# A change to a kernel

A Trainium2 kernel in raw Bass. Each change is traced through the code before it is run; then its result is given, and at the end why.

## The inputs

From the reference program:

~~~python
kernel_name = 'mk_conv_seq_d4_conv_nchw64_r4_9de1a8'
~~~

The reference program's inputs, by name, type and shape:

~~~text
x: float32 [8, 16, 64, 64]
L0_conv_ln_w: float32 [16]
L0_conv_ln_b: float32 [16]
L0_conv_w01: float32 [16, 1, 1, 7]
L0_conv_b01: float32 [16]
L0_conv_w11: float32 [16, 1, 1, 11]
L0_conv_b11: float32 [16]
L0_conv_w21: float32 [16, 1, 1, 21]
L0_conv_b21: float32 [16]
L0_conv_w02: float32 [16, 1, 7, 1]
L0_conv_b02: float32 [16]
L0_conv_w12: float32 [16, 1, 11, 1]
L0_conv_b12: float32 [16]
L0_conv_w22: float32 [16, 1, 21, 1]
L0_conv_b22: float32 [16]
L0_conv_proj_w: float32 [16, 16]
L0_conv_proj_b: float32 [16]
L1_conv_gauss_kernel: float32 [9, 9]
L1_conv_w1: float32 [16, 32]
L1_conv_b1: float32 [32]
L1_conv_w2: float32 [32, 1]
L1_conv_b2: float32 [1]
L2_conv_shift1: float32 [1, 16, 1, 1]
L2_conv_shift2: float32 [1, 16, 1, 1]
L2_conv_weight: float32 [16, 16, 3, 3]
L2_conv_w1: float32 [1, 16, 1, 1]
L2_conv_gamma: float32 [16]
L2_conv_beta: float32 [16]
L2_conv_running_mean: float32 [16]
L2_conv_running_var: float32 [16]
L3_conv_gauss_kernel: float32 [9, 9]
L3_conv_w1: float32 [16, 32]
L3_conv_b1: float32 [32]
L3_conv_w2: float32 [32, 1]
L3_conv_b2: float32 [1]
~~~

## The kernel

This version passes the check below. Parts that the changes do not touch are left out, as marked.

~~~python
from contextlib import ExitStack
import numpy as np
import concourse.bass as bass
from concourse import mybir
F32 = mybir.dt.float32
ALU = mybir.AluOpType
ACT = mybir.ActivationFunctionType
P = 128
B, C, H, W = 8, 16, 64, 64
HEADS = 8
CP = C // HEADS
PIX = H * W
BANK = 512
ROWS = BANK // W
# ... lines 15 to 21 stand in the diff
R = KG // 2
BLK = 8
PADDED = H + 2 * R
CB = W // BLK
RB = H // BLK
QC = 2 * BLK
HIDDEN = 32
HALF = B // 2
# ... lines 30 to 33 left out
VECS = ["ln_w", "ln_b", "proj_b", "shift1", "shift2", "gamma", "beta", "mean", "var", "w1",
        "g1_b1", "g1_b2", "g3_b1", "g3_b2"]
VEC = {name: i for i, name in enumerate(VECS)}
def spread(ap, shape):
    return ap.broadcast_to(list(shape))
def build(nc, d, out):
    keep = ExitStack()
    with keep:
        def sb(stack, name, shape):
            return stack.enter_context(nc.sbuf_tensor(name, shape, F32))
        def sem(name):
            return keep.enter_context(nc.semaphore(name))
        ident = sb(keep, "ident", [P, P])
        vec = sb(keep, "vec", [P, len(VECS)])
# ... lines 48 to 50 left out
        ps = keep.enter_context(nc.psum_tensor("ps", [P, 8, BANK], F32))
        zeroed = sem("zeroed")
        with ExitStack() as l0:
            x0 = sb(l0, "x0", [P, PIX])
            xrow = sb(l0, "xrow", [P, HEADS, B, H])
            xcol = sb(l0, "xcol", [P, HEADS, B, W])
            toep = sb(l0, "toep", [P, 2, HEADS, W])
            ptab = sb(l0, "ptab", [P, HEADS, HEADS, CP])
            beta = sb(l0, "beta_o", [P, 2, HEADS])
            projblk = sb(l0, "projblk", [P, P])
            const_in = sem("const_in")
            with ExitStack() as ln:
                l0_norm(nc, sem, lambda n, s: sb(ln, n, s), d, ident, vec, ones, pad_a, pad_b, ps, x0,
                        xrow, xcol, toep, ptab, beta, projblk, const_in, zeroed)
            attn = sb(l0, "attn", [P, B, HEADS, H])
            with ExitStack() as hd:
                l0_heads(nc, sem, lambda n, s: sb(hd, n, s), ident, ones, ps,
                         xrow, xcol, toep, ptab, beta, attn)
            with ExitStack() as fin:
                l0_out(nc, sem, lambda n, s: sb(fin, n, s), ident, vec, ps, x0, attn, projblk, pad_a)
        with ExitStack() as g:
            blur(nc, sem, lambda n, s: sb(g, "g1_" + n, s), "g1", d, ident, vec, ps, pad_a, pad_a, None)
        with ExitStack() as c:
            binconv(nc, sem, lambda n, s: sb(c, n, s), d, vec, ps, pad_a, pad_b)
        with ExitStack() as g:
            blur(nc, sem, lambda n, s: sb(g, "g3_" + n, s), "g3", d, ident, vec, ps, pad_b, None, out)
def l0_norm(nc, sem, sb, d, ident, vec, ones, pad_a, pad_b, ps, x0, xrow, xcol, toep, ptab, beta,
# ... lines 78 to 85 stand in the diff
    xc = sb("xc", [P, PIX])
    sq = sb("sq", [P, PIX])
    var = sb("var", [P, PXT * B])
    std = sb("std", [P, PXT * B])
# ... lines 90 to 102 stand in the diff
    rstd_ready = sem("rstd_ready")
    rstd_wide = [sem(f"rstd_wide{cp}") for cp in range(CP)]
    rstd_spread = sem("rstd_spread")
    scaled = sem("scaled")
    normed = sem("normed")
# ... lines 108 to 149 stand in the diff
            mm.then_inc(bias_mm, 1)
            pe.wait_ge(squared, CHUNKS)
            pe.wait_ge(xc_copied, CHUNKS)
            for t in range(PXT):
# ... lines 154 to 160 stand in the diff
                    for cp in range(CP):
                        pe.wait_ge(rstd_wide[cp], t // 4 + 1)
                tr = pe.transpose(ps[:, t // 4, P * (t % 4):P * (t % 4) + P],
                                  wide[:, t].rearrange("p c b n -> p (c b n)"), ident[:])
                if t % 4 == 3:
                    tr.then_inc(rstd_spread, 1)
            for g in range(CHUNKS):
                pe.wait_ge(normed, g + 1)
                for hh in range(ROWS):
                    h = ROWS * g + hh
                    for cp in range(CP):
                        mm = pe.matmul(ps[64 * cp:64 * cp + 64, g, 64 * hh:64 * hh + 64],
                                       sq[:, W * h:W * h + W], ident[:, 64 * cp:64 * cp + 64],
                                       start=True, stop=True)
                mm.then_inc(turned, 1)
            cols = sq[:].rearrange("p (h w) -> p w h", w=W)
            for g in range(CHUNKS):
# ... lines 178 to 181 left out
                for ww in range(ROWS):
                    w = ROWS * g + ww
                    for cp in range(CP):
                        mm = pe.matmul(ps[64 * cp:64 * cp + 64, g, 64 * ww:64 * ww + 64],
                                       cols[:, w, :], ident[:, 64 * cp:64 * cp + 64],
                                       start=True, stop=True)
                mm.then_inc(turned, 1)
        def turned_out(lay, g):
            return lay[:].rearrange("p n b h -> p h b n")[:, ROWS * g:ROWS * g + ROWS]
        def turned_in(g):
            return ps[:, g, :].rearrange("p (h b n) -> p h b n", h=ROWS, b=B)
        def widen(copy, j, cp):
            tiles = slice(4 * j, 4 * j + 4)
            copy(wide[:, tiles, cp], spread(rstd[:, tiles, :].unsqueeze(3), [P, 4, B, HEADS]))\
# ... lines 196 to 201 stand in the diff
            act.wait_ge(eps_added, 1)
            act.activation(std[:], var[:], ACT.Sqrt).then_inc(rooted, 1)
            act.wait_ge(rstd_ready, 1)
            for j in range(CHUNKS):
                widen(act.copy, j, 1)
            for j in range(CHUNKS):
                act.wait_ge(scaled, j + 1)
                act.activation(sq[:, j * BANK:(j + 1) * BANK], xc[:, j * BANK:(j + 1) * BANK],
                               ACT.Identity, bias=vec[:, VEC["ln_b"]:VEC["ln_b"] + 1],
                               scale=vec[:, VEC["ln_w"]:VEC["ln_w"] + 1]).then_inc(normed, 1)
            for lay, base in ((xrow, 0), (xcol, CHUNKS)):
                for g in range(1, CHUNKS, 2):
                    act.wait_ge(turned, base + g + 1)
                    act.copy(turned_out(lay, g), turned_in(g)).then_inc(evac_s, 1)
        @block.vector
        def _(dve):
# ... lines 218 to 227 stand in the diff
                    src = ps[64 * cp:64 * cp + 64, 4, C * t:C * t + C].rearrange("p (n c) -> p c n", c=CP)
                    dve.tensor_copy(beta[64 * cp:64 * cp + 64, t, :], src[:, cp, :]).then_inc(bias_read, 1)
            dve.wait_ge(var_mm, 1)
            dve.tensor_scalar(var[:], ps[:, 7, 0:PXT * B], LN_EPS, None, ALU.add).then_inc(eps_added, 1)
            dve.wait_ge(rooted, 1)
# ... lines 233 to 244 left out
def l0_heads(nc, sem, sb, ident, ones, ps, xrow, xcol, toep, ptab, beta, attn):
    wts = [sb(f"wts{t}", [P, HEADS, CP, W]) for t in range(2)]
    o1r = [sb(f"o1r{s}", [P, B, H]) for s in range(2)]
    o2c = [sb(f"o2c{s}", [P, B, W]) for s in range(2)]
    o1c = sb("o1c", [P, B, W])
# ... lines 250 to 282 left out
    def wait_apart(eng, semaphore, value):
        eng.wait_ge(semaphore, value)
        eng.nop(nofuse=True)
    def conv(pe, m, k):
# ... lines 287 to 292 left out
        mm = pe.matmul(ps[:, t, :], wts[t][:, n].rearrange("p c w -> p (c w)"),
                       src[:, n].rearrange("p b h -> p (b h)"), start=(n == 0), stop=(n == HEADS - 1))
        if n == HEADS - 1:
            mm.then_inc(conv_mm, 1)
    def turn(pe, a, s):
        if not (isinstance(a, int) and a == 0):
            pe.wait_ge(exped, 2 * a)
        wait_apart(pe, conv_out, 2 * a + 2)
        for first in range(2):
            for b in range(B):
                for i, (src, bank) in enumerate(((o1r[s], 2), (o2c[s], 3))):
                    lo, hi = QUAD[first ^ i]
                    mm = pe.matmul(ps[lo:hi, bank, 64 * b:64 * b + 64], src[lo:hi, b, :],
                                   ident[lo:hi, lo:hi], start=True, stop=True)
                    if first == 1 and b == B - 1:
                        mm.then_inc(tr_mm, 1)
    def square_sums(pe, a):
        if not (isinstance(a, int) and a == 0):
            pe.wait_ge(prob, 2 * a)
        for t in range(4):
            pe.wait_ge(sq_ready, 4 * a + t + 1)
            for k in range(4):
                mm = pe.matmul(ps[:, 4, 4 * t + k:4 * t + k + 1], sqs[:, t, P * k:P * k + P],
                               ones[:], start=True, stop=True)
        mm.then_inc(nsq_mm, 1)
    def spread_norms(pe, a):
# ... lines 319 to 321 left out
        for t in range(4):
            for k in range(4):
                tr = pe.transpose(ps[:, 4 + t, P * k:P * k + P],
                                  spread(rn[:, 4 * t + k:4 * t + k + 1], [P, P]), ident[:])
            tr.then_inc(rn_spread, 1)
    def scores(pe, a):
        for t, (q, k) in enumerate(((q1, k1), (q2, k2))):
# ... lines 329 to 332 left out
            for b in range(B):
                for lo, hi in QUAD:
                    mm = pe.matmul(ps[lo:hi, 2 + t, 64 * b:64 * b + 64], k[:, b, :], q[:, b, :],
                                   start=True, stop=True)
            mm.then_inc(score_mm, 1)
    def z_sums(pe, a):
        pe.wait_ge(exped, 2 * a + 2)
        for t in range(2):
            for k in range(4):
                mm = pe.matmul(ps[:, 2, 4 * t + k:4 * t + k + 1],
                               e[t][0:64, 2 * k:2 * k + 2, :].rearrange("p b i -> p (b i)"),
                               ones[0:64, :], start=True, stop=True)
        mm.then_inc(z_mm, 1)
    def spread_z(pe, a):
        pe.wait_ge(rz_ready, a + 1)
        for t in range(2):
            for k in range(4):
                tr = pe.transpose(ps[:, 4 + t, P * k:P * k + P],
                                  spread(rz[:, 4 * t + k:4 * t + k + 1], [P, P]), ident[:])
            tr.then_inc(rz_spread, 1)
    def outputs(pe, a):
        wait_apart(pe, prob, 2 * a + 2)
        for first in range(2):
            for b0 in range(B // 2):
                steps = []
                for i, (b, bank) in enumerate(((b0, 7), (b0 + 4, 6))):
                    lo, hi = QUAD[first ^ i]
                    o = ps[lo:hi, bank, 64 * b0:64 * b0 + 64]
                    steps.append([(o, o1c[lo:hi, b, :], e[0][lo:hi, b, :]),
                                  (o, e[1][lo:hi, b, :], o2r[lo:hi, b, :]),
                                  (o, q2[lo:hi, b, :], ident[lo:hi, lo:hi])])
                for k in range(3):
                    for st in steps:
                        mm = pe.matmul(*st[k], start=(k == 0), stop=(k == 2))
        mm.then_inc(av_mm, 1)
    def pe_head(pe, m, s, conv_on, attn_on):
        a = m - 1
        k = 0
        def some(n):
            nonlocal k
            if conv_on:
# ... lines 374 to 383 stand in the diff
            some(n)
    def act_head(act, m, s, conv_on, attn_on):
        a = m - 1
        def square(t, src):
            act.activation(sqs[:, t, :], src[:].rearrange("p b h -> p (b h)"), ACT.Square).then_inc(sq_ready, 1)
        def conv_evac(t):
            act.wait_ge(conv_mm, 2 * m + t + 1)
            dst = (o1r, o2c)[t][s]
            if not (isinstance(m, int) and m < 2):
                act.wait_ge(tr_mm, 2 * (m - 1))
            act.activation(dst[:].rearrange("p b h -> p (b h)"), ps[:, t, :], ACT.Identity,
                           bias=beta[:, t, bass.ds(m, 1)], scale=1.0).then_inc(conv_out, 1)
        if attn_on:
            act.wait_ge(tr_mm, 2 * a + 2)
            if not (isinstance(a, int) and a == 0):
# ... lines 399 to 402 left out
            if not (isinstance(a, int) and a == 0):
# ... lines 404 to 421 left out
    def dve_head(dve, a, s):
        first = isinstance(a, int) and a == 0
# ... lines 424 to 445 left out
        for i, bank in enumerate((7, 6)):
            ins = dve.tensor_tensor(attn[:, 4 * i:4 * i + 4, bass.ds(a, 1), :].rearrange("p b o h -> p b (o h)"),
                                    ps[:, bank, 0:256].rearrange("p (b h) -> p b h", b=4),
                                    q1[:, 4 * i:4 * i + 4, :], ALU.add)
        ins.then_inc(attn_out, 1)
    def pool_weights(pool, m, t):
        if not (isinstance(m, int) and m == 0):
            wait_apart(pool, conv_mm, 2 * (m - 1) + t + 1)
        shape = [P, HEADS, CP, W]
        pool.tensor_tensor(wts[t][:], spread(toep[:, t].unsqueeze(2), shape),
                           spread(ptab[:, :, bass.ds(m, 1), :].rearrange("p n o c -> p n (o c)").unsqueeze(3), shape),
# ... lines 457 to 470 stand in the diff
        def _(pe):
            pe_head(pe, 0, 0, True, False)
            pe_head(pe, 1, 1, True, True)
            with pe.Fori(0, 3) as i:
                for p in range(2):
                    pe_head(pe, 2 * i + 2 + p, p, True, True)
            pe_head(pe, HEADS, 0, False, True)
        @block.scalar
        def _(act):
            act_head(act, 0, 0, True, False)
            act_head(act, 1, 1, True, True)
            with act.Fori(0, 3) as i:
                for p in range(2):
                    act_head(act, 2 * i + 2 + p, p, True, True)
            act_head(act, HEADS, 0, False, True)
        @block.vector
        def _(dve):
            dve_head(dve, 0, 0)
            with dve.Fori(0, 3) as i:
                for p in range(2):
                    dve_head(dve, 2 * i + 1 + p, 1 - p)
            dve_head(dve, HEADS - 1, 1)
# ... lines 493 to 504 left out
def l0_out(nc, sem, sb, ident, vec, ps, x0, attn, projblk, pad):
# ... lines 506 to 514 left out
    def copied(eng, g):
        eng.wait_ge(copied_v if g % 2 == 0 else copied_s, g // 2 + 1)
    with nc.Block() as block:
        @block.tensor
        def _(pe):
# ... lines 520 to 523 left out
            for g in range(CHUNKS):
                for hh in range(ROWS):
                    for cp in range(CP):
                        mm = pe.matmul(ps[64 * cp:64 * cp + 64, g, W * hh:W * hh + W],
                                       planes[:, ROWS * g + hh], ident[:, 64 * cp:64 * cp + 64],
                                       start=True, stop=True)
                mm.then_inc(turned, 1)
# ... lines 531 to 539 left out
        def _(dve):
            pb = vec[:, VEC["proj_b"]:VEC["proj_b"] + 1]
            dve.tensor_tensor(bias2[:], pb, pb, ALU.add).then_inc(bias2_ready, 1)
            dve.wait_ge(bias2_ready, 1)
            def add(g):
                dve.wait_ge(projected, g + 1)
                dve.scalar_tensor_tensor(
# ... lines 547 to 549 left out
                    op0=ALU.add, op1=ALU.add).then_inc(added, 1)
# ... lines 551 to 558 left out
def blur(nc, sem_, sb, tag, d, ident, vec, ps, pad, normed_to, out):
    def sem(name):
        return sem_(f"{tag}_{name}")
# ... lines 562 to 585 left out
    xt_out = sem("xt_out")
# ... lines 587 to 589 left out
    small = sem("small")
# ... lines 591 to 605 left out
    O_BANK, NT_BANK, XT_BANK, MLP_BANK = 4, 5, 6, 7
    def is0(r):
        return isinstance(r, int) and r == 0
    def pe_hidden(pe, r, i):
# ... lines 610 to 615 stand in the diff
        pe.matmul(ps[:, MLP_BANK, :], w1[:, i, :], pad[:, rows, R:R + W],
                  start=True, stop=True).then_inc(hid_mm, 1)
    def pe_ks(pe, r):
        pe.wait_ge(hid_out, 2 * r + 2)
        for k in range(4):
            for i in range(2):
                px = hid[i][:, 2 * k:2 * k + 2].rearrange("p t r c -> p (t r c)")
                mm = pe.matmul(ps[:, MLP_BANK, B * k + HALF * i:B * k + HALF * i + HALF], px, w2[:],
# ... lines 624 to 636 stand in the diff
        if u == 0:
            pe.wait_ge(small, 4 * r + 4)
        if not (is0(r) and u < 4):
            pe.wait_ge(logit, 8 * r + u - 3)
        for k in range(4):
            tr = pe.transpose(ps[:, u % 4, P * k:P * k + P], spread(scl[s][:, k, u:u + 1], [P, P]),
                              ident[:])
        tr.then_inc(scl_spread, 1)
    def pe_blur(pe, r, s, i, part):
        if part == 0:
            pe.wait_ge(weight, 8 * r + 4 * i + 4)
            pe.wait_ge(xt_out, 2 * r + 4)
            if not (is0(r) and i == 0):
                pe.wait_ge(num_out, 2 * r + i)
        for cb in range(4 * part, 4 * part + 4):
            for t in range(2):
                for j in range(HALF):
                    b = HALF * i + j
                    mm = pe.matmul(ps[32 * j:32 * j + 32, O_BANK, 64 * cb:64 * cb + 64],
                                   xt[(s + t) % 2][:, cb, b, :], wgt[b][:, t, cb, :],
                                   start=(t == 0), stop=(t == 1))
        if part == 1:
            mm.then_inc(blurred, 1)
    def pe_turn(pe, r, i):
        pe.wait_ge(num_out, 2 * r + i + 1)
        if i == 1:
            pe.wait_ge(mixed, 2 * r + 1)
        elif not is0(r):
            pe.wait_ge(enhanced, r)
        for k in range(4):
            tr = pe.transpose(ps[:, NT_BANK, P * k:P * k + P], num[i][:, P * k:P * k + P], ident[:])
        tr.then_inc(num_turned, 1)
    def pe_low(pe, r):
        pe.wait_ge(mixed, 2 * r + 2)
        for k in range(4):
# ... lines 672 to 709 stand in the diff
            act.wait_ge(ks_mm, r)
        act.activation(hid[i][:].rearrange("p k r c -> p r k c"),
                       ps[:, MLP_BANK, :].rearrange("p (r k c) -> p r k c", r=BLK, k=CB), ACT.Relu,
                       bias=vec[:, VEC[tag + "_b1"]:VEC[tag + "_b1"] + 1], scale=1.0).then_inc(hid_out, 1)
    def act_xt(act, g, s, k):
        act.wait_ge(xt_mm, 2 * g + k + 1)
# ... lines 716 to 722 stand in the diff
        act.activation(w, w, ACT.Exp).then_inc(weight, 1)
    def act_num(act, r, i):
        act.wait_ge(blurred, 2 * r + i + 1)
# ... lines 726 to 748 stand in the diff
            dve.wait_ge(ks_mm, r + 1)
            dve.tensor_scalar(sm[0][:], ps[:, MLP_BANK, 0:4 * B], vec[:, VEC[tag + "_b2"]:VEC[tag + "_b2"] + 1],
                              0.0, ALU.add, ALU.max).then_inc(small, 1)
            return
        dve.wait_ge(small, 4 * r + k)
        if k == 1:
            dve.tensor_scalar(sm[1][:], sm[0][:], 20.0, 1.0, ALU.mult, ALU.add).then_inc(small, 1)
        if k == 2:
            dve.tensor_tensor(sm[2][:], sm[1][:], sm[1][:], ALU.mult).then_inc(small, 1)
        if k == 3:
            dve.reciprocal(flat, sm[2][:]).then_inc(small, 1)
    def dve_logit(dve, r, u):
        dve.wait_ge(scl_spread, 8 * r + u + 1)
        if not is0(r):
            dve.wait_ge(blurred, 2 * r + u // 4 - 1)
        shape = [P, 2, CB, BLK * BLK]
        s_in = ps[:, u % 4, :].rearrange("p (k m) -> p k m", k=CB).unsqueeze(1)
        dve.tensor_tensor(wgt[u][:], spread(gband[:].unsqueeze(2), shape), spread(s_in, shape),
                          ALU.mult).then_inc(logit, 1)
    def dve_mix(dve, r, i):
        nt = ps[:, NT_BANK, :].rearrange("p (k b m) -> p k b m", k=4, b=HALF)
        dve.wait_ge(num_turned, 2 * r + i + 1)
        dve.reciprocal(rz[:], nt[:, :, :, C]).then_inc(rz_ready, 1)
        dve.wait_ge(rz_ready, 2 * r + i + 1)
        if i == 0 and not is0(r):
            dve.wait_ge(low_mm, r)
        for cp in range(CP):
            ins = dve.tensor_tensor(mix[:, :, cp, HALF * i:HALF * i + HALF, :],
                                    nt[:, :, :, HEADS * cp:HEADS * cp + HEADS],
                                    spread(rz[:].unsqueeze(3), [P, 4, HALF, HEADS]), ALU.mult)
        ins.then_inc(mixed, 1)
    def dve_enhance(dve, r):
        dve.wait_ge(low_mm, r + 1)
        rows = pad[:, bass.ds(BLK * r + R, BLK), R:R + W].rearrange("p r (k c) -> p r k c", c=BLK)
        low = ps[:, NT_BANK, :].rearrange("p (k r c) -> p r k c", k=CB, r=BLK)
        dve.tensor_tensor(rows, rows, low, ALU.add).then_inc(enhanced, 1)
    def dve_stats(dve, r):
# ... lines 786 to 820 stand in the diff
            for t, name in ((w1, "w1"), (w2, "w2"), (gband, "gband")):
                sp.dma_start(t[:], d[f"{tag}_{name}"]).then_inc(loaded, 16)
            sp.dma_start(gmask[:], d["gmask"]).then_inc(loaded, 16)
            sp.dma_start(perm[:], d["perm"]).then_inc(loaded, 16)
            if out is not None:
                for j in range(4):
                    sp.wait_ge(finished, j + 1)
                    cols = slice(j * PIX // 4, (j + 1) * PIX // 4)
                    for cp in range(CP):
                        sp.dma_start(out[cp][:, cols], result[64 * cp:64 * cp + 64, cols]).then_inc(stored, 16)
                sp.wait_ge(stored, 16 * 4 * CP)
        @block.gpsimd
        def _(pool):
# ... lines 834 to 841 stand in the diff
                pool.memset(xt[s][:, :, :, C:2 * C], 0.0).then_inc(const_ready, 1)
            pool.wait_ge(const_ready, 2)
            for s in range(2):
                pool.memset(xt[s][:, :, :, C:C + 1], 1.0).then_inc(const_ready, 1)
            stage(1, 1)
            with pool.Fori(0, 3) as i:
                for p in range(2):
                    stage(2 * i + 2 + p, p)
            stage(RB, 0)
        @block.tensor
        def _(pe):
            pe.wait_ge(loaded, 80)
# ... lines 854 to 862 stand in the diff
            act_hidden(act, 0, 0)
# ... lines 864 to 869 stand in the diff
        @block.vector
        def _(dve):
            dve.wait_ge(loaded, 80)
            dve.scalar_tensor_tensor(out=gband[:].rearrange("p t m -> p (t m)"),
                                     in0=gband[:].rearrange("p t m -> p (t m)"), scalar=-4.5,
                                     in1=gmask[:].rearrange("p t m -> p (t m)"),
                                     op0=ALU.mult, op1=ALU.add).then_inc(band_ready, 1)
            for k in range(4):
                dve_small(dve, 0, 0, k)
            dve.wait_ge(band_ready, 1)
            rows_of(dve, dve_row)
            dve.wait_ge(stat, RB)
            dve.bn_aggr(mv[:], stats[:].rearrange("p r s -> p (r s)")).then_inc(tail, 1)
            dve.wait_ge(tail, 1)
            dve.tensor_scalar(std[:, 0:1], mv[:, 1:2], NORM_EPS, None, ALU.add).then_inc(tail, 1)
# ... lines 885 to 887 left out
            for j in range(4):
                rows = pad[:, R + 16 * j:R + 16 * j + 16, R:R + W]
                dst = rows if out is None else result[:, j * PIX // 4:(j + 1) * PIX // 4]\
                    .rearrange("p (h w) -> p h w", w=W)
                dve.tensor_scalar(dst, rows, mv[:, 0:1], rstd[:, 0:1], ALU.subtract, ALU.mult)\
                    .then_inc(finished, 1)
def binconv(nc, sem_, sb, d, vec, ps, pad, pad_to):
    def sem(name):
        return sem_("c_" + name)
    T = 9
# ... lines 898 to 910 left out
    prep = sem("prep")
# ... lines 912 to 919 left out
    def scale_rows(dve, dst, k):
        dve.wait_ge(prep, k)
        return dve.tensor_tensor(dst[:], wb[:], spread(w1row[:].unsqueeze(1), [P, T, P]), ALU.mult)
    with nc.Block() as block:
        @block.sync
        def _(sp):
            for t, name in ((raw, "c_weight"), (w1row, "c_w1row"), (onehot, "onehot"), (valid, "valid")):
                sp.dma_start(t[:], d[name]).then_inc(loaded, 16)
        @block.tensor
        def _(pe):
            pe.wait_ge(prep, 6)
            k = 0
            for i, w in enumerate((wb, wb1)):
                for t in range(T):
                    mm = pe.matmul(ps[0:T, 7, 0:P], sh[:, i, t, :], w[:, t, :],
                                   start=(k == 0), stop=(k == 2 * T - 1))
                    k += 1
            mm.then_inc(const_mm, 1)
            pe.wait_ge(const_out, 1)
            pe.wait_ge(prep, 8)
            for g in range(CHUNKS):
                bank = g % 4
# ... lines 942 to 950 left out
        def _(act):
            act.wait_ge(prep, 5)
            act.activation(bn[:, 1:2], bn[:, 0:1], ACT.Sqrt).then_inc(rooted, 1)
            act.wait_ge(prep, 12)
# ... lines 955 to 961 left out
        def _(dve):
            wf = wb[:].rearrange("p t m -> p (t m)")
            dve.wait_ge(loaded, 64)
            dve.tensor_scalar(pos[:], raw[:], 0.0, None, ALU.is_gt).then_inc(prep, 1)
            dve.wait_ge(prep, 1)
            dve.scalar_tensor_tensor(out=wf, in0=raw[:], scalar=0.0, in1=pos[:], op0=ALU.is_lt,
                                     op1=ALU.subtract).then_inc(prep, 1)
            dve.tensor_scalar(sh[:, 0], onehot[:], col("shift1"), -1.0, ALU.mult, ALU.mult).then_inc(prep, 1)
            dve.tensor_scalar(sh[:, 1], onehot[:], col("shift2"), -1.0, ALU.mult, ALU.mult).then_inc(prep, 1)
            dve.tensor_scalar(bn[:, 0:1], col("var"), NORM_EPS, None, ALU.add).then_inc(prep, 1)
            scale_rows(dve, wb1, 2).then_inc(prep, 1)
            dve.wait_ge(prep, 6)
            dve.tensor_tensor(wsum[:], wb[:], wb1[:], ALU.add).then_inc(prep, 1)
            dve.wait_ge(prep, 7)
            dve.tensor_scalar(wsum[:].rearrange("p t m -> p (t m)"), wsum[:].rearrange("p t m -> p (t m)"),
                              -1.0, None, ALU.mult).then_inc(prep, 1)
            dve.wait_ge(const_mm, 1)
            dve.tensor_copy(const[:], ps[0:T, 7, 0:P]).then_inc(const_out, 1)
            dve.wait_ge(rooted, 1)
            dve.reciprocal(bn[:, 0:1], bn[:, 1:2]).then_inc(prep, 1)
            dve.wait_ge(prep, 9)
            dve.tensor_tensor(bn[:, 2:3], bn[:, 0:1], col("gamma"), ALU.mult).then_inc(prep, 1)
            dve.wait_ge(prep, 10)
            dve.tensor_tensor(bn[:, 3:4], bn[:, 2:3], col("mean"), ALU.mult).then_inc(prep, 1)
            dve.wait_ge(prep, 11)
            dve.tensor_tensor(bn[:, 3:4], col("beta"), bn[:, 3:4], ALU.subtract).then_inc(prep, 1)
            for g in range(CHUNKS):
                dve.wait_ge(affine, g + 1)
                rows = lambda t: t[:, R + ROWS * g:R + ROWS * g + ROWS, R:R + W]
                dve.tensor_tensor(lin[g % 2][:], lin[g % 2][:], rows(pad), ALU.add).then_inc(resid, 1)
                dve.wait_ge(resid, g + 1)
                dve.tensor_scalar(rows(pad_to), lin[g % 2][:], 1.0, -1.0, ALU.min, ALU.max).then_inc(clipped, 1)
def shape_constants():
    ident = np.eye(P, dtype=np.float32)
    plane_b = (np.arange(P) // HEADS) % B
# ... lines 997 to 1008 stand in the diff
    v = (qj[:, None, None] - pc[None, None, :]) + 0 * u
    inside = (u >= 0) & (u < KG) & (v >= 0) & (v < KG)
    gmask = np.where(inside, 0.0, OFF_BAND).astype(np.float32)
    perm = np.eye(P, dtype=np.float32).reshape(P, CP, B, HEADS).transpose(0, 2, 1, 3).reshape(P, P)
    onehot = np.broadcast_to(np.eye(9, dtype=np.float32), (P, 9, 9)).copy()
    valid = np.zeros((9, H, W), np.float32)
# ... lines 1015 to 1021 stand in the diff
    part = np.arange(P)
    plane_cp, plane_b, plane_n = part // 64, (part // HEADS) % B, part % HEADS
    chan = CP * plane_n + plane_cp
    f = {k: np.asarray(x) for k, x in i.items()}
    a["x"] = f["x"]
    vec = np.zeros((P, len(VECS)), np.float32)
    for name, src in (("ln_w", "L0_conv_ln_w"), ("ln_b", "L0_conv_ln_b"), ("proj_b", "L0_conv_proj_b"),
# ... lines 1029 to 1032 left out
        vec[:, VEC[name]] = f[src].reshape(C)[chan]
    for tag, lay in (("g1", "L1_conv_"), ("g3", "L3_conv_")):
        vec[:, VEC[tag + "_b1"]] = f[lay + "b1"][part % HIDDEN]
        vec[:, VEC[tag + "_b2"]] = f[lay + "b2"][0]
        w1 = np.zeros((P, 2, HALF, HIDDEN), np.float32)
        w1[part, plane_b // HALF, plane_b % HALF] = f[lay + "w1"][chan]
        a[tag + "_w1"] = w1.reshape(P, 2, P)
        w2 = np.zeros((P, HALF), np.float32)
        w2[part, part // HIDDEN] = f[lay + "w2"][part % HIDDEN, 0]
        a[tag + "_w2"] = w2
        g = np.zeros((P, 2, BLK * BLK), np.float32)
# ... lines 1044 to 1051 stand in the diff
    pw = f["L0_conv_proj_w"]
    a["bias_rhs"] = np.concatenate([pw.T] * 3 + [f["L0_conv_proj_b"][None]])
    ptab = pw.reshape(HEADS, CP, HEADS, CP).transpose(3, 2, 0, 1)
    a["ptab"] = np.repeat(ptab, 64, axis=0)
    same = plane_b[:, None] == plane_b[None, :]
    ii, oo = np.nonzero(same)
    blk = np.zeros((P, P), np.float32)
    blk[ii, oo] = pw[chan[oo], chan[ii]]
    a["projblk"] = blk
    wt = f["L2_conv_weight"].reshape(C, C, 9)
    cw = np.zeros((P, 9, P), np.float32)
    cw[ii, :, oo] = wt[chan[oo], chan[ii]]
    a["c_weight"] = cw.reshape(P, 9 * P)
    a["c_w1row"] = np.repeat(f["L2_conv_w1"].reshape(1, C)[:, chan], P, axis=0)
    return {k: np.ascontiguousarray(x) for k, x in a.items()}
def kernel(**inputs):
# ... lines 1068 to 1072 left out
    out = nc.dram_tensor("out", (B, C, H, W), F32, kind="ExternalOutput").ap()
# ... lines 1074 to 1077 left out
~~~

## The check

Each version is built for the chip and then run in the instruction-level simulator with its race detector on. The run must end, and the outputs must be finite and agree with the reference within bounds. A version can fail by a data race, a semaphore race, a deadlock, NaN or inf, wrong values, a read of memory that it has not written, or a refusal by the build. The simulator fills memory that was never written with NaN and refuses most reads of bytes that still belong to an earlier tile.

## Change 1, to the kernel above

~~~diff
--- before.py
+++ after.py
@@ -15,7 +15,6 @@
 CHUNKS = PIX // BANK
 PXT = PIX // P
 KW = (21, 11, 7)
-TAPS = sum(KW)
 CENTRE = KW[0] // 2
 BAND = H + W - 1
 KG = 9
@@ -78,8 +77,7 @@
             projblk, const_in, zeroed):
     centre = sb("centre", [P, P])
     meansel = sb("meansel", [P, B])
-    shift_eye = sb("shift_eye", [TAPS, BAND])
-    taps = sb("taps", [TAPS, 2, CP, HEADS])
+    tpart = sb("tpart", [P, len(KW), 2, HEADS, W])
     nb = len(KW) * C + 1
     bias_lhs = sb("bias_lhs", [nb, 2])
     bias_rhs = sb("bias_rhs", [nb, C])
@@ -90,13 +88,14 @@
     rstd = sb("rstd", [P, PXT, B])
     wide = sb("wide", [P, PXT, CP, B, HEADS])
     x_in = [sem(f"x_in{j}") for j in range(4)]
+    centre_in = sem("centre_in")
     centred = sem("centred")
     xc_copied = sem("xc_copied")
     squared = sem("squared")
     bias_mm = sem("bias_mm")
     bias_read = sem("bias_read")
-    toep_mm = sem("toep_mm")
-    toep_read = sem("toep_read")
+    toep_in = sem("toep_in")
+    toep_sum = sem("toep_sum")
     var_mm = sem("var_mm")
     eps_added = sem("eps_added")
     rooted = sem("rooted")
@@ -108,42 +107,45 @@
     turned = sem("turned")
     evac_v = sem("evac_v")
     evac_s = sem("evac_s")
-    CONSTS = 11
+    CONSTS = 7
     with nc.Block() as block:
         @block.sync
         def _(sp):
             xv = d["x"].rearrange("b (n cp) h w -> cp b n (h w)", cp=CP)
-            sp.dma_start(centre[:], d["centre"]).then_inc(const_in, 16)
+            sp.dma_start(centre[:], d["centre"]).then_inc(centre_in, 16)
             for j in range(4):
                 cols = slice(j * PIX // 4, (j + 1) * PIX // 4)
                 for cp in range(CP):
                     sp.dma_start(x0[64 * cp:64 * cp + 64, cols],
                                  xv[cp].rearrange("b n f -> (b n) f")[:, cols]).then_inc(x_in[j], 16)
-            for t, name in ((ident, "ident"), (vec, "vec"), (meansel, "meansel"),
-                            (shift_eye, "shift_eye"), (taps, "taps"), (bias_lhs, "bias_lhs"),
-                            (bias_rhs, "bias_rhs"), (ptab, "ptab"), (projblk, "projblk")):
-                sp.dma_start(t[:], d[name]).then_inc(const_in, 16)
+            for t in range(2):
+                for k in range(len(KW)):
+                    for cp in range(CP):
+                        start = ((t * len(KW) + k) * C + cp) * BAND + W - 1
+                        windows = bass.AP(tensor=d["taps"].tensor, offset=start,
+                                          ap=[[-1, W], [CP * BAND, HEADS], [1, W]])
+                        sp.dma_start(tpart[64 * cp:64 * cp + 64, k, t], windows).then_inc(toep_in, 16)
         @block.gpsimd
         def _(pool):
             pool.memset(ones[:], 1.0).then_inc(zeroed, 1)
             pool.memset(pad_a[:], 0.0).then_inc(zeroed, 1)
             pool.memset(pad_b[:], 0.0).then_inc(zeroed, 1)
+            flat = lambda k: tpart[:, k].rearrange("p t n w -> p (t n w)")
+            pool.wait_ge(toep_in, 16 * 2 * len(KW) * CP)
+            pool.tensor_tensor(flat(0), flat(0), flat(1), ALU.add).then_inc(toep_sum, 1)
+            pool.wait_ge(toep_sum, 1)
+            pool.tensor_tensor(toep[:].rearrange("p t n w -> p (t n w)"), flat(0), flat(2), ALU.add)\
+                .then_inc(toep_sum, 1)
         @block.tensor
         def _(pe):
-            pe.wait_ge(const_in, 16 * (CONSTS - 1))
+            pe.wait_ge(centre_in, 16)
             for j in range(CHUNKS):
                 if j % 2 == 0:
                     pe.wait_ge(x_in[j // 2], 32)
                 pe.matmul(ps[:, j, :], centre[:], x0[:, j * BANK:(j + 1) * BANK],
                           start=True, stop=True).then_inc(centred, 1)
+            pe.wait_ge(const_in, 16 * CONSTS)
             pe.wait_ge(xc_copied, 5)
-            for t in range(2):
-                for w in range(W):
-                    s = W - 1 - w
-                    for cp in range(CP):
-                        mm = pe.matmul(ps[64 * cp:64 * cp + 64, t, HEADS * w:HEADS * w + HEADS],
-                                       shift_eye[:, s:s + W], taps[:, t, cp, :], start=True, stop=True)
-                mm.then_inc(toep_mm, 1)
             for t in range(2):
                 mm = pe.matmul(ps[:, 4, C * t:C * t + C], spread(bias_lhs[:, t:t + 1], [nb, P]),
                                bias_rhs[:], start=True, stop=True)
@@ -154,7 +156,6 @@
                 mm = pe.matmul(ps[:, 7, B * t:B * t + B], sq[:, P * t:P * t + P], meansel[:],
                                start=True, stop=True)
             mm.then_inc(var_mm, 1)
-            pe.wait_ge(toep_read, 2)
             pe.wait_ge(bias_read, 4)
             for t in range(PXT):
                 if t % 4 == 0:
@@ -196,6 +197,10 @@
                 .then_inc(rstd_wide[cp], 1)
         @block.scalar
         def _(act):
+            for t, name in ((meansel, "meansel"), (ident, "ident"), (vec, "vec"), (bias_lhs, "bias_lhs"),
+                            (bias_rhs, "bias_rhs"), (ptab, "ptab"), (projblk, "projblk")):
+                act.dma_start(t[:], d[name]).then_inc(const_in, 16)
+            act.wait_ge(const_in, 16 * CONSTS)
             for j in range(CHUNKS):
                 act.wait_ge(xc_copied, j + 1)
                 act.activation(sq[:, j * BANK:(j + 1) * BANK], xc[:, j * BANK:(j + 1) * BANK], ACT.Square).then_inc(squared, 1)
@@ -218,10 +223,6 @@
             for j in range(CHUNKS):
                 dve.wait_ge(centred, j + 1)
                 dve.tensor_copy(xc[:, j * BANK:(j + 1) * BANK], ps[:, j, :]).then_inc(xc_copied, 1)
-            for t in range(2):
-                dve.wait_ge(toep_mm, t + 1)
-                dve.tensor_copy(toep[:, t], ps[:, t, :].rearrange("p (w n) -> p n w", n=HEADS))\
-                    .then_inc(toep_read, 1)
             dve.wait_ge(bias_mm, 1)
             for t in range(2):
                 for cp in range(CP):
@@ -374,10 +375,10 @@
                 for _ in range(n):
                     conv(pe, m, k)
                     k += 1
-        some(2)
-        for step, n in ((lambda: turn(pe, a, 1 - s), 3), (lambda: square_sums(pe, a), 3),
+        some(1)
+        for step, n in ((lambda: turn(pe, a, 1 - s), 3), (lambda: square_sums(pe, a), 4),
                         (lambda: spread_norms(pe, a), 3), (lambda: scores(pe, a), 2),
-                        (lambda: z_sums(pe, a), 2), (lambda: spread_z(pe, a), 1),
+                        (lambda: z_sums(pe, a), 1), (lambda: spread_z(pe, a), 2),
                         (lambda: outputs(pe, a), 0)):
             if attn_on:
                 step()
@@ -457,14 +458,13 @@
                            ALU.mult).then_inc(wts_ready, 1)
     def pool_head(pool, m, build_on, attn_on):
         a = m - 1
-        if build_on:
-            pool_weights(pool, m + 1, 0)
         if attn_on:
             pool.wait_ge(nsq_ready, a + 1)
             if not (isinstance(a, int) and a == 0):
                 pool.wait_ge(rn_spread, 4 * a)
             pool.tensor_tensor(rn[:], nsq[:], half[:], ALU.pow).then_inc(rn_ready, 1)
         if build_on:
+            pool_weights(pool, m + 1, 0)
             pool_weights(pool, m + 1, 1)
     with nc.Block() as block:
         @block.tensor
@@ -610,6 +610,8 @@
         if i == 0:
             if not is0(r):
                 pe.wait_ge(small, 4 * (r - 1) + 1)
+            if not is0(r):
+                pe.wait_ge(xt_out, 2 * r)
         else:
             pe.wait_ge(hid_out, 2 * r + 1)
         rows = bass.ds(BLK * r + R, BLK)
@@ -624,13 +626,16 @@
                                start=True, stop=True)
         mm.then_inc(ks_mm, 1)
     def pe_xt(pe, g, s, k):
+        bank = (XT_BANK, MLP_BANK)[k]
         if k == 0:
             pe.wait_ge(staged, g + 1)
-        if not (is0(g) and k == 0):
-            pe.wait_ge(xt_out, 2 * g + k)
+            if not is0(g):
+                pe.wait_ge(xt_out, 2 * g - 1)
+        else:
+            pe.wait_ge(small, 4 * g + 1)
         for j in range(4):
             cb = 4 * k + j
-            tr = pe.transpose(ps[:, XT_BANK, P * j:P * j + P],
+            tr = pe.transpose(ps[:, bank, P * j:P * j + P],
                               tile[s][:, cb].rearrange("p r c -> p (r c)"), perm[:])
         tr.then_inc(xt_mm, 1)
     def pe_spread(pe, r, s, u):
@@ -672,38 +677,38 @@
             px = mix[:, k].rearrange("p c b n -> p (c b n)")
             tr = pe.transpose(ps[:, NT_BANK, P * k:P * k + P], px, ident[:])
         tr.then_inc(low_mm, 1)
-    def pe_row(pe, r, s, main, lag, prep):
+    def pe_row(pe, r, s, do):
         for u in range(B):
-            if main:
-                pe_spread(pe, r, s, u)
-            if u == 0 and prep:
-                pe_hidden(pe, r + 1, 0)
-            if u == 1 and lag:
+            if u + 2 < B:
+                if do.main:
+                    pe_spread(pe, r, s, u + 2)
+            elif do.next:
+                pe_spread(pe, r + 1, 1 - s, u + 2 - B)
+            if u == 0 and do.main:
+                pe_xt(pe, r + 1, 1 - s, 0)
+            if u == 1 and do.next:
+                pe_ks(pe, r + 1)
+            if u == 2 and do.lag:
+                pe_turn(pe, r - 1, 0)
                 pe_blur(pe, r - 1, 1 - s, 1, 0)
-            if u == 2:
-                if lag:
-                    pe_blur(pe, r - 1, 1 - s, 1, 1)
-                if main:
-                    pe_xt(pe, r + 1, 1 - s, 0)
-            if u == 3:
-                if lag:
+            if u == 3 and do.lag:
+                pe_blur(pe, r - 1, 1 - s, 1, 1)
+            if u == 3 and do.main:
+                pe_xt(pe, r + 1, 1 - s, 1)
+            if u == 5:
+                if do.lag:
                     pe_turn(pe, r - 1, 1)
-                if prep:
-                    pe_hidden(pe, r + 1, 1)
-            if u == 4:
-                if main:
-                    pe_xt(pe, r + 1, 1 - s, 1)
-                if prep:
-                    pe_ks(pe, r + 1)
-            if u == 5:
-                if lag:
+                if do.after_next:
+                    pe_hidden(pe, r + 2, 0)
+            if u == 6 and do.main:
+                pe_blur(pe, r, s, 0, 0)
+            if u == 7:
+                if do.lag:
                     pe_low(pe, r - 1)
-                if main:
-                    pe_blur(pe, r, s, 0, 0)
-            if u == 6 and main:
-                pe_blur(pe, r, s, 0, 1)
-            if u == 7 and main:
-                pe_turn(pe, r, 0)
+                if do.main:
+                    pe_blur(pe, r, s, 0, 1)
+                if do.after_next:
+                    pe_hidden(pe, r + 2, 1)
     def act_hidden(act, r, i):
         act.wait_ge(hid_mm, 2 * r + i + 1)
         if not is0(r):
@@ -716,7 +721,7 @@
         if not (isinstance(g, int) and g < 2):
             act.wait_ge(blurred, 2 * (g - 1))
         act.copy(xt[s][:, 4 * k:4 * k + 4, :, 0:C],
-                 ps[:, XT_BANK, :].rearrange("p (k b m) -> p k b m", k=4, b=B)).then_inc(xt_out, 1)
+                 ps[:, (XT_BANK, MLP_BANK)[k], :].rearrange("p (k b m) -> p k b m", k=4, b=B)).then_inc(xt_out, 1)
     def act_weight(act, r, u):
         act.wait_ge(logit, 8 * r + u + 1)
         w = wgt[u][:].rearrange("p t k m -> p (t k m)")
@@ -726,23 +731,24 @@
         if not is0(r):
             act.wait_ge(num_turned, 2 * r + i - 1)
         act.copy(num[i][:], ps[:, O_BANK, :]).then_inc(num_out, 1)
-    def act_row(act, r, s, main, lag, prep):
+    def act_row(act, r, s, do):
         for u in range(B):
-            if main:
+            if do.main:
                 act_weight(act, r, u)
-            if u == 0 and prep:
-                act_hidden(act, r + 1, 0)
-            if u == 2 and lag:
-                act_num(act, r - 1, 1)
             if u == 3:
-                if main:
+                if do.lag:
+                    act_num(act, r - 1, 1)
+                if do.main:
                     act_xt(act, r + 1, 1 - s, 0)
-                if prep:
-                    act_hidden(act, r + 1, 1)
-            if u == 4 and main:
+            if u == 4 and do.main:
                 act_xt(act, r + 1, 1 - s, 1)
-            if u == 6 and main:
-                act_num(act, r, 0)
+            if u == 5 and do.after_next:
+                act_hidden(act, r + 2, 0)
+            if u == 7:
+                if do.main:
+                    act_num(act, r, 0)
+                if do.after_next:
+                    act_hidden(act, r + 2, 1)
     def dve_small(dve, r, s, k):
         flat = scl[s][:].rearrange("p k b -> p (k b)")
         if k == 0:
@@ -786,35 +792,34 @@
         dve.wait_ge(enhanced, r + 1)
         dve.bn_stats(stats[:, bass.ds(r, 1), :].rearrange("p o s -> p (o s)"),
                      pad[:, bass.ds(BLK * r + R, BLK), R:R + W]).then_inc(stat, 1)
-    def dve_row(dve, r, s, main, lag, prep):
+    def dve_row(dve, r, s, do):
         for u in range(B):
-            if main:
+            if do.main:
                 dve_logit(dve, r, u)
-            if u == 0 and lag:
+            if u == 0 and do.lag2:
+                dve_enhance(dve, r - 2)
+            if u == 1 and do.lag2:
+                dve_stats(dve, r - 2)
+            if 1 < u < 5 and do.next:
+                dve_small(dve, r + 1, 1 - s, u - 2)
+                if u == 4:
+                    dve_small(dve, r + 1, 1 - s, 3)
+            if u == 3 and do.lag:
                 dve_mix(dve, r - 1, 0)
-            if u == 4 and lag:
+            if u == 5 and do.lag:
                 dve_mix(dve, r - 1, 1)
-            if u == 5 and prep:
-                dve_small(dve, r + 1, 1 - s, 0)
-            if u == 6:
-                if prep:
-                    dve_small(dve, r + 1, 1 - s, 1)
-                if lag:
-                    dve_enhance(dve, r - 1)
-                if prep:
-                    dve_small(dve, r + 1, 1 - s, 2)
-            if u == 7:
-                if lag:
-                    dve_stats(dve, r - 1)
-                if prep:
-                    dve_small(dve, r + 1, 1 - s, 3)
+    class Row:
+        def __init__(self, r):
+            self.main, self.lag, self.lag2 = r < RB, 0 < r <= RB, r > 1
+            self.next, self.after_next = r + 1 < RB, r + 2 < RB
     def rows_of(eng, row):
-        row(eng, 0, 0, True, False, True)
-        with eng.Fori(0, (RB - 2) // 2) as i:
+        for r in range(2):
+            row(eng, r, r, Row(r))
+        with eng.Fori(0, 2) as i:
             for p in range(2):
-                row(eng, 2 * i + 1 + p, 1 - p, True, True, True)
-        row(eng, RB - 1, 1, True, True, False)
-        row(eng, RB, 0, False, True, False)
+                row(eng, 2 * i + 2 + p, p, Row(2))
+        for r in range(RB - 2, RB + 2):
+            row(eng, r, r % 2, Row(r))
     with nc.Block() as block:
         @block.sync
         def _(sp):
@@ -834,8 +839,10 @@
             def stage(g, s):
                 if not (isinstance(g, int) and g < 2):
                     pool.wait_ge(xt_mm, 2 * (g - 1))
-                for cb in range(CB):
-                    ins = pool.tensor_copy(tile[s][:, cb], pad[:, bass.ds(BLK * g, BLK), BLK * cb:BLK * cb + QC])
+                for odd in range(2):
+                    cols = pad[:, bass.ds(BLK * g, BLK), BLK * odd:BLK * odd + W]
+                    ins = pool.tensor_copy(tile[s][:].rearrange("p (k o) r c -> p o k r c", o=2)[:, odd],
+                                           cols.rearrange("p r (k c) -> p k r c", c=QC))
                 ins.then_inc(staged, 1)
             stage(0, 0)
             for s in range(2):
@@ -854,9 +861,13 @@
             pe_hidden(pe, 0, 0)
             pe_xt(pe, 0, 0, 0)
             pe_hidden(pe, 0, 1)
+            pe_ks(pe, 0)
             pe_xt(pe, 0, 0, 1)
-            pe_ks(pe, 0)
+            pe_hidden(pe, 1, 0)
+            pe_hidden(pe, 1, 1)
             pe.wait_ge(const_ready, 4)
+            pe_spread(pe, 0, 0, 0)
+            pe_spread(pe, 0, 0, 1)
             rows_of(pe, pe_row)
         @block.scalar
         def _(act):
@@ -864,6 +875,8 @@
             act_xt(act, 0, 0, 0)
             act_hidden(act, 0, 1)
             act_xt(act, 0, 0, 1)
+            act_hidden(act, 1, 0)
+            act_hidden(act, 1, 1)
             rows_of(act, act_row)
             act.wait_ge(tail, 2)
             act.activation(std[:, 1:2], std[:, 0:1], ACT.Sqrt).then_inc(rooted, 1)
@@ -997,12 +1010,6 @@
     same = plane_b[:, None] == plane_b[None, :]
     centre = (ident - same / C).astype(np.float32)
     meansel = ((plane_b[:, None] == np.arange(B)) / C).astype(np.float32)
-    shift_eye = np.zeros((TAPS, BAND), np.float32)
-    row = 0
-    for width in KW:
-        for k in range(width):
-            shift_eye[row, k + (KW[0] - width) // 2 + (W - 1) - CENTRE] = 1.0
-            row += 1
     qi, qj = np.divmod(np.arange(P), QC)
     pr, pc = np.divmod(np.arange(BLK * BLK), BLK)
     u = qi[:, None, None] + BLK * np.arange(2)[None, :, None] - pr[None, None, :]
@@ -1015,7 +1022,7 @@
     for t in range(9):
         dh, dw = t // 3 - 1, t % 3 - 1
         valid[t, max(0, -dh):H - max(0, dh), max(0, -dw):W - max(0, dw)] = 1.0
-    return {"ident": ident, "centre": centre, "meansel": meansel, "shift_eye": shift_eye,
+    return {"ident": ident, "centre": centre, "meansel": meansel,
             "perm": perm, "gmask": gmask, "onehot": onehot, "valid": valid.reshape(9, PIX)}, (u, v, inside)
 def lay_out(i):
     a, (u, v, inside) = shape_constants()
@@ -1044,8 +1051,12 @@
         g[inside] = f[lay + "gauss_kernel"][u[inside], v[inside]]
         a[tag + "_gband"] = g
     a["vec"] = vec
-    taps = [np.concatenate([f["L0_conv_w" + k + str(t)].reshape(C, -1).T for k in "210"]) for t in (1, 2)]
-    a["taps"] = np.stack(taps, 1).reshape(TAPS, 2, HEADS, CP).transpose(0, 1, 3, 2)
+    taps = np.zeros((2, len(KW), C, BAND), np.float32)
+    for t in range(2):
+        for k, width in enumerate(KW):
+            last = W - 1 + CENTRE - (KW[0] - width) // 2
+            taps[t, k, :, last - width + 1:last + 1] = f[f"L0_conv_w{2 - k}{t + 1}"].reshape(C, width)[:, ::-1]
+    a["taps"] = taps
     one = np.ones(1, np.float32)
     a["bias_lhs"] = np.stack([np.concatenate([f["L0_conv_b" + k + str(t)] for k in "210"] + [one])
                               for t in (1, 2)], 1)
~~~

### Trace

1. Hunks in order.
- `TAPS` goes; `shift_eye`, `taps` tiles become `tpart`.
- `centre_in`, `toep_in`, `toep_sum` replace `toep_mm`, `toep_read`; `CONSTS` 11 to 7.
- sync DMAs: centre, x, then 12 window DMAs; Pool sums into `toep`.
- PE drops the toep matmuls (banks 0, 1) and the `toep_read` wait; ACT issues seven constant DMAs; DVE drops the toep copies.
- Heads: conv counts redistributed; Pool pow goes before both weight builds.
- Blur: `pe_hidden` gets an `xt_out` wait; `pe_xt` k=1 uses MLP_BANK; all three row schedules change; `Row`, `rows_of` rows 0 to 9; `stage` uses two copies; new prologues.
- Host: `taps` becomes (2,3,16,127).

2. Are the window addresses in bounds? `start` is a channel row plus 63. Element (p,n,w) adds -p + 254n + w, so the in-row index is 63-p+w, from 0 to 126, with BAND 127. The channel is 2n+cp, matching `chan`. The destination `tpart[64*cp:64*cp+64, k, t]` is [64,8,64], with partitions in dim 0. The negative step is only on the DRAM side, and the last dimension is contiguous.

3. Are the values the same? Old: `shift_eye` row k is one at k+off+53, read at 63-w+p, so k = p-w+10-off. New: `last` = 73-off, reversed weights put tap kk at last-kk; with index 63-p+w, kk = 10-off+p-w. Equal. For width 21 the slots are 53..73. `w{2 - k}` pairs 21, 11, 7 with w2, w1, w0, as "210" did.

4. Pool sums: `toep_in` needs 16*2*3*2 = 192, exactly 12 DMAs at 16, so the wait is for the full count. The second add reads flat(0) written by the first, and `pool.wait_ge(toep_sum, 1)` stands between. Both adds use SBUF only, which Pool may access. `toep` is next read in `l0_heads`, after this Block ends.

5. Constants. The old list plus centre is 10 DMAs, and the old wait was 16*(11-1), so that count agreed. Now seven names, 7*16 = 112, waited by ACT before any read of `vec` and by PE before `bias_lhs`, `meansel`, `ident`. Centre has its own semaphore at 16. The printed DVE lines read no constant before its semaphores chain through PE. DVE lines 233 to 244 are left out.

6. Which waits went with the toep blocks? Banks 0 and 1 were last read by the `xc` copies, and PE waits `xc_copied` for CHUNKS before the transposes. Bank 4 for the bias matmul needs `xc_copied` 5, present; its reuse needs `bias_read` 4, present. Space: `tpart` adds 12288 bytes; the tiles live in this phase come to about 162 KB per partition, clear of roughly 208 KiB usable.

7. Heads. Convs: 1+3+4+3+2+1+2 = 16, still 2*HEADS. Prefixes were 2,5,8,11,13,15,16 and are 1,4,8,11,13,14,16. Conv k=7 is still issued in the group after `square_sums`, and k=15 still after `spread_z`. Pool now does pow first: `nsq_ready` a+1 depends on `square_sums(a)`, behind convs of head m, whose weights `pool_head(m-1)` built. `pool_weights(m+1,0)` needs conv_mm 2m+1, reached without anything Pool gives later than pow. No cycle in the printed lines; parts of the ACT and DVE heads are left out.

8. MLP_BANK, middle row r. PE order: u1 `pe_ks(r+1)`, u3 `pe_xt(r+1,1)`, u5 `pe_hidden(r+2,0)`, u7 `pe_hidden(r+2,1)`. ks needs hid_out 2r+4, so both hidden reads are over. xt k=1 waits small 4(r+1)+1, which is the DVE read of the ks sums. hidden(r+2,0) waits xt_out 2r+4, which is `act_xt(r+1,1)`. hidden(r+2,1) waits hid_out 2r+5. Every occupant is drained before the next. XT_BANK: xt(g,0) waits xt_out 2g-1, the act copy of (g-1,0).

9. Deadlock in row r? PE u0: spread u=2 needs logit 8r-1, from row r-1. u2: spread 4 needs logit 8r+1; turn(r-1,0) needs enhanced r-1, made at DVE u0, which needs low_mm r-1 from PE row r-1 u7. blur(r-1,1) needs weight 8r, xt_out 2r+2, num_out 2r-1, all from row r-1. u3: xt(r+1,1) needs small k=0 at DVE u2, which needs ks_mm r+2 from PE u1. DVE u3 mix(r-1,0) needs num_turned 2r-1 (PE u2) and low_mm r-1. DVE u4 logit needs blurred 2r, PE u3. u5: turn(r-1,1) needs num_out 2r (ACT u3) and mixed 2r-1 (DVE u3). hidden(r+2,0) needs ACT u4. u6: spread(r+1,0) needs small 4(r+1)+4 (DVE u4) and logit 8r+5 (DVE u4). blur(r,0) needs num_out 2r. u7: spread(r+1,1) needs logit 8r+6, DVE u5; low(r-1) needs mixed 2r, DVE u5; hidden(r+2,1) needs ACT u5. ACT u7 needs blurred 2r+1, issued at PE u7 ahead of that hidden. Each edge points backwards.

10. Ends. Prologue: hidden(0,0), xt(0,0), hidden(0,1), ks(0), xt(0,1) needs small 1, hidden(1,0) needs xt_out 2, and ACT follows that order. DVE runs small(0,0..3) first. Row 0 skips lag. Fori gives r = 2..5, where all flags of `Row(2)` hold, since 5+2 < 8. Rows 6 to 9 are integers: after_next false at 6, next false at 7, only lag and lag2 at 8, only lag2 at 9, so enhance and stats run for 0..7 and `stat` reaches 8.

11. Buffer reuse. `scl[1-s]` is rewritten after ks(r+1), which PE issues after spread(r-1,7); matmuls complete in order. NT_BANK: low(r-2), enhance(r-2), turn(r-1,0), mix, turn(r-1,1), mix, low(r-1), each waited. `num[0]` is rewritten at num_turned 2r-1, `num[1]` at 2r-2, both right. `wgt[u]` is guarded by blurred 2r-1 or 2r. `xt` slot of r-1 is overwritten after blurred 2r. `hid` waits ks_mm.

12. Pad in place. stage(g) reads padded rows 8g..8g+7; enhance(g-1) writes 8g-4..8g+3, an overlap. enhance(g-1) needs low_mm g, behind blur(g-1), whose `pe.wait_ge(xt_out, 2 * r + 4)` includes xt(g), hence staged g+1. enhance(g-2) ends at 8g-5, no overlap. hidden reads its own block long before its enhance.

13. Stage copy: odd columns start at 8*odd with 16-wide groups, so cb = 2k+odd starts at 8cb, as before; cb=7 ends at 72, the padded width. Three free dimensions each side. Each core takes its instructions in order, so the last copy's increment covers the first.

14. Weighing: no fault found. The riskiest new access is `pe_xt` with k=1 writing MLP_BANK; `pe.wait_ge(small, 4 * g + 1)` closes it before, and `pe.wait_ge(xt_out, 2 * r)` in `pe_hidden` after. What remains is the negative-step DRAM pattern, for which the Trainium skill states no bar, and the left-out head lines. The forecast is a pass.

Verdict before the run: it passes the check (chance of passing: 87 in 100).

### Result

The version was refused by the build.

~~~text
ValueError: I-61: neuron-cc cannot compile the DMA traced at kernel.py:127. Its source access pattern on in_taps is [[-1, 64], [254, 8], [1, 64]] ([step, count] in elements, after Bass reshaped it to match the other side), starting at element 63. Dim 0 has a step of -1, and only a later dim may step backwards through DRAM. Issue one DMA for each step of dim 0, or copy in forward order and reorder afterwards (a matmul with a flipped identity reverses the partitions of finite values).
  line 1087, in kernel: r = run_bass_kernel_spmd(nc, [{f"in_{k}": x for k, x in arrays.items()}], core_ids=[0])
~~~

## Trying a fix

The build refuses a window DMA from `d["taps"]`. `windows` has `[[-1, W], [CP * BAND, HEADS], [1, W]]`, which is the message's `[[-1, 64], [254, 8], [1, 64]]`; element 63 is `W - 1` at t = k = cp = 0. The backward step is dim 0, which feeds the 64 partitions of `tpart`, and the message allows one only in a later dim. All 12 DMAs of this change share the pattern. Partition p needs `63 - p + w`, so p and w run oppositely in any stored order. A repair has to read forward and reorder on chip: with mirrored rows, element p + v gives column w = 63 - v. Pool's second add can place those columns in `toep`, avoiding a last DMA dim of step -1 or 768 single-partition DMAs.

~~~diff
--- before.py
+++ after.py
@@ -122,7 +122,7 @@
                 for k in range(len(KW)):
                     for cp in range(CP):
-                        start = ((t * len(KW) + k) * C + cp) * BAND + W - 1
+                        start = ((t * len(KW) + k) * C + cp) * BAND
                         windows = bass.AP(tensor=d["taps"].tensor, offset=start,
-                                          ap=[[-1, W], [CP * BAND, HEADS], [1, W]])
+                                          ap=[[1, W], [CP * BAND, HEADS], [1, W]])
                         sp.dma_start(tpart[64 * cp:64 * cp + 64, k, t], windows).then_inc(toep_in, 16)
         @block.gpsimd
@@ -135,6 +135,8 @@
             pool.tensor_tensor(flat(0), flat(0), flat(1), ALU.add).then_inc(toep_sum, 1)
             pool.wait_ge(toep_sum, 1)
-            pool.tensor_tensor(toep[:].rearrange("p t n w -> p (t n w)"), flat(0), flat(2), ALU.add)\
-                .then_inc(toep_sum, 1)
+            for w in range(W):
+                v = W - 1 - w
+                ins = pool.tensor_tensor(toep[:, :, :, w], tpart[:, 0, :, :, v], tpart[:, 2, :, :, v], ALU.add)
+            ins.then_inc(toep_sum, 1)
         @block.tensor
         def _(pe):
@@ -1055,6 +1057,6 @@
     for t in range(2):
         for k, width in enumerate(KW):
-            last = W - 1 + CENTRE - (KW[0] - width) // 2
-            taps[t, k, :, last - width + 1:last + 1] = f[f"L0_conv_w{2 - k}{t + 1}"].reshape(C, width)[:, ::-1]
+            first = W - 1 - CENTRE + (KW[0] - width) // 2
+            taps[t, k, :, first:first + width] = f[f"L0_conv_w{2 - k}{t + 1}"].reshape(C, width)
     a["taps"] = taps
     one = np.ones(1, np.float32)
~~~

Every DMA dim now steps forward. Index p + v reaches 126, inside BAND of 127. With v = 63 - w the tap is p - w + 10 minus the width offset, as before. The DMA count and the wait for 192 stay, and no tile grows. The 64 column adds follow `toep_sum` and write disjoint columns, with the last one signalling. Risks are another refusal of the overlapping source windows and a fault in the untested schedules that the refusal hid. Chance of passing: 77 in 100.

The patched version deadlocked.

~~~text
DeadlockException: Deadlock detected!
simulate(): machine quiescent with 32 timeline(s) still parked — deadlock:
  core 0 I-3434: parked on DeviceAcquire { device: Engine { engine: PE, component: WAIT_STAGE }, role: OTHER, parts: DeviceParts { mask: 65535, mode: 0 } }
  core 0 I-3434: parked on SemWait { wait: SyncWait { sync_type: semaphore, id: 162, ant_name: Some("g1_small"), wait_mode: sem_ge_imm, wait_value: Some(33), wait_reg: None }, receive_overhead_ns: 29 }
  core 0 I-3435: parked on DeviceAcquire { device: Engine { engine: PE, component: WAIT_STAGE }, role: OTHER, parts: DeviceParts { mask: 65535, mode: 0 } }
  core 0 I-3436: parked on DeviceAcquire { device: Engine { engine: PE, component: WAIT_STAGE }, role: OTHER, parts: DeviceParts { mask: 65535, mode: 0 } }
[cut]
~~~

### A second try, on top of the first

The run shows the first fault gone: the build accepts the forward windows, and a second fault that the refusal hid now appears. The printed part of the message, cut after I-3436, parks PE on `g1_small` at 33. In row 7 `do.main` calls `pe_xt` with g = 8 and k = 1, whose `pe.wait_ge(small, 4 * g + 1)` asks for 33. `dve_small` raises `small` four times for each of rows 0 to 7, and `do.next` is false in row 7, so it stops at 32. The change set this off by moving k = 1 to MLP_BANK. Group 8 has no sums to wait for: the bank's last content is group 7's second transposes. Its guard has to be their ACT copy, the sixteenth `xt_out`. Both blurs share the line.

~~~diff
--- before.py
+++ after.py
@@ -634,4 +634,6 @@
             if not is0(g):
                 pe.wait_ge(xt_out, 2 * g - 1)
+        elif isinstance(g, int) and g == RB:
+            pe.wait_ge(xt_out, 2 * g)
         else:
             pe.wait_ge(small, 4 * g + 1)
~~~

ACT makes `xt_out` 16 in row 6, before PE needs it in row 7, and the copies of group 8 then raise it to the 18 that the last blurs want. Rows 8 and 9 ask for nothing beyond weight 64, `num_out` 16, `mixed` 16 and `low_mm` 8, all produced. Group 8 is always an integer, and the loop stops at group 6. What remains is a race in the rearranged rows that the deadlock hid. Chance of passing: 85 in 100.

The patched version passed the check.

The run confirms both repairs together in the simulator; the patched version was not run on a chip. They cure the faults. The new `pe.wait_ge(xt_out, 2 * g)` adds no order: in row 7 `pe_blur` for row 6 has already waited with `pe.wait_ge(xt_out, 2 * r + 4)`, also 16. What is given up is the single second add: 64 column adds now fill `toep`, while the window DMAs and the new schedules stay. Two sentences of the tries go too far. Reading forward and reordering on chip is one repair, not the only one, since the message also offers one DMA for each step of dim 0. Rows 8 and 9 also wait for `xt_out` 18, `blurred` 16, `num_turned` 16, `rz_ready` 16 and `enhanced` 8, all of which are produced.

## Why change 1 failed

The build's rule decides the first fault: a DRAM source may not step backwards in dim 0. It comes from the message. Before the change no printed DMA stepped backwards: PE built the table from `shift_eye[:, s:s + W]`, and the reversal `s = W - 1 - w` only chose a slice in SBUF.

The second fault follows from how a semaphore wait works: it ends only if enough increments are produced. Blocks 0 to 7 have sums, but transposes run for groups 0 to 8, so a wait tied to the next block's sums has no producer for the last group. The old `pe_xt` was safe, because its `pe.wait_ge(xt_out, 2 * g + k)` counted copies, which ACT makes for every group, the last included.

On a chip. The build refuses this version, so no program exists and nothing reaches a chip.

The trace in hindsight. Step 2 met the pattern and closed it on bounds, with "The negative step is only on the DRAM side". It took a backward step on that side as harmless whatever its dimension, while `-1` stands in dim 0. Step 14 named the pattern as a remaining risk, yet forecast a pass without settling it.

Step 10 is also false where it concludes that `stat` reaches 8: PE stops in row 7, as the second run showed. Step 8 checked the wait on `small` only for a middle row, and step 10 listed where `next` turns false without recounting that wait for the call that `do.main` still makes. In the patched version group `RB` waits on `xt_out` instead.

To carry over. When a change hand-builds a DRAM access pattern for a DMA, check the sign of each step by dimension as well as the bounds: this builder refuses a backward step in dim 0 and allows one only in a later dimension. When a wait count is tied to work on the next row, recount it at the last row, where that work is switched off.
